# Transformer layer: causal grouped attention, quantised cross-attention and feed-forward

A Trainium2 kernel in raw Bass, and a series of changes to it. Each change is traced through the code, then its result is given.

The kernel normalises `x`, projects it into `qstack`, `kstack` and `vext` as float16 high and low parts, and runs causal attention over 16 groups `G`, eight key heads for each of two batches. For each group the tensor engine writes row scores to PSUM banks 3 and 4, the vector engine takes row maxima into `mt`, and these come back as extra rows of `qstack`, so that the transposed scores reach `exp` with the maximum already subtracted. The scalar engine writes the high part `ph` of the probabilities, the vector engine and GpSimd write the low part `pl`, and `values` multiplies them by `vext`, whose last column sums the denominator. The output projection, a quantised cross-attention with the context and a fixed-point feed-forward layer follow. All five engines run their own instruction streams, and named semaphores with running counts order every exchange.

## The inputs

The reference program's inputs, by name, type and shape:

~~~text
x: float32 [2, 512, 1024]
ctx_4096: float32 [2, 1024, 1024]
L0_attn_Wq: float32 [1024, 1024]
L0_attn_Wk: float32 [1024, 256]
L0_attn_Wv: float32 [1024, 256]
L0_attn_Wo: float32 [1024, 1024]
L0_xattn_x1_scale: float32 [1]
L0_xattn_x1_zp: float32 [1]
L0_xattn_x2_scale: float32 [1]
L0_xattn_x2_zp: float32 [1]
L0_ffn_weight: float32 [1024, 1024]
L0_ffn_bias: float32 [1024]
~~~

## The kernel

This version passes the check below. Parts that the changes do not touch are left out, as marked.

~~~python
from contextlib import ExitStack
import numpy as np
import concourse.bass as bass
import concourse.mybir as mybir
F32 = mybir.dt.float32
F16 = mybir.dt.float16
ALU = mybir.AluOpType
ACT = mybir.ActivationFunctionType
AX = mybir.AxisListType
P = 128
B, T, D = 2, 512, 1024
S2 = 1024
HEADS, KV, DH = 32, 8, 32
HG = HEADS // KV
HALF = DH // 2
KT = D // P
TT = T // P
NT = B * TT
NG = B * KV
VW = 2 * DH + 1
EPS = 1e-5
X_SCALE = 2.0 ** 6
W_SCALE = 2.0 ** 8
QK_SCALE = 2.0 ** 2
V_SCALE = 2.0 ** 4
P_LOG_SCALE = 12 * float(np.log(2.0))
M_UNIT = 2.0 ** 7
MASKED = -60000.0
EXP_SCALE = 1.0 / (QK_SCALE ** 2 * float(np.sqrt(DH)))
MAGIC = 1.5 * 2.0 ** 23
QMAX = 255.0
Q16MIN, Q16MAX, FRAC = -32768.0, 32767.0, 256.0
SEG = [0, 512, 1024, 896]
SCORES = 1280
QK_ROWS = 3 * DH
ST_ROWS = QK_ROWS + 2
def build(nc, x, ctx_in, wq, wk, wv, wo, s1, z1, s2, z2, ffn_w, ffn_b, rope_t, ident_t, half_t, out):
    x_tiles = x.rearrange("b (t p) d -> p (b t) d", p=P)
    out_tiles = out.rearrange("b (t p) d -> p (b t) d", p=P)
    ctx_tiles = ctx_in.rearrange("b (k p) n -> p (b k) n", p=P)
    ffn_tiles = ffn_w.rearrange("(n p) k -> p n k", p=P)
    w_src = [wk, wv] + [wq[:, 256 * c:256 * c + 256] for c in range(4)] + [wo[:, 256 * c:256 * c + 256] for c in range(4)]
    NCH = len(w_src)
    PERMUTED = [c == 0 or 2 <= c < 6 for c in range(NCH)]
    W_AT = np.cumsum([0] + [4 if p else 1 for p in PERMUTED]).tolist()
    with ExitStack() as es:
        def sb(name, shape, dt):
            return es.enter_context(nc.sbuf_tensor(name, shape, dt))
        def sem(name):
            return es.enter_context(nc.semaphore(name))
# ... lines 51 to 55 left out
        wo_reg = sb("wo_reg", [P, 2 * 8 * KT * P], F16)
        wo_sb = wo_reg[:, :].rearrange("p (s n k c) -> p s n k c", s=2, n=8, k=KT)
        ffT = wo_reg[:, :].rearrange("p (s k n) -> p s k n", s=2, k=KT)
        qstack = sb("qstack", [P, HEADS, T], F16)
        kreg = sb("kreg", [P, NG * T // 2], F32)
        kstack = kreg[:, :].bitcast(F16).rearrange("p (g t) -> p g t", g=NG)
        vext = sb("vext", [P, TT, NG, VW], F16)
        rope = sb("rope", [P, 2, T], F32)
        ident = sb("ident", [P, P], F32)
        halves = sb("halves", [P, 4, P], F16)
        ident_h, ident_m, mask_s, mask_st = (halves[:, i, :] for i in range(4))
        ones_h = sb("ones_h", [P, P], F16)
        s1reg = sb("s1reg", [P, 8192], F32)
        stat = sb("stat", [P, NT, 2, 6], F32)
        mv = sb("mv", [P, NT, 2], F32)
        rt = sb("rt", [P, 6, NT], F32)
        mt = sb("mt", [P, HG, TT], F32)
        mh = sb("mh", [P, 2, HG * TT], F16)
        mrow = sb("mrow", [2 * HG * TT, P], F16)
        rcp = sb("rcp", [P, 2, TT], F32)
# ... lines 76 to 106 left out
        ps = es.enter_context(nc.psum_tensor("ps", [P, 8, 512], F32))
        st_ps = ps[:, 0:3, :].rearrange("p a n -> p (a n)")
        PV, OT, FILL, FLAG = 5, 6, 7, 0
        def mt_ps(G):
            bank = PV if isinstance(G, int) and G == 0 else OT
            return ps[:, bank, :].bitcast(F16)[0:2 * HG * TT, 0:P]
        scr = nc.dram_tensor("rope_scratch", (NG + 4, HG, 2, HALF, 2, T), F16, kind="Internal").ap()
# ... lines 114 to 149 left out
        ft_done, ft_hi, ft_lo = sem("ft_done"), sem("ft_hi"), sem("ft_lo")
        xq_clip, xq_round = sem("xq_clip"), sem("xq_round")
        par_ready, xn_ready, bias_in = sem("par_ready"), sem("xn_ready"), sem("bias_in")
        acc_done, acc_scaled, out_clipped, out_scaled = sem("acc_done"), sem("acc_scaled"), sem("out_clipped"), sem("out_scaled")
        out_pool, out_dve = sem("out_pool"), sem("out_dve")
        out_written = [sem(f"out_written{i}") for i in range(4)]
        gram_done = sem("gram_done")
        peak_done, ind_ready, ind_sum, flag_ready = sem("peak_done"), sem("ind_ready"), sem("ind_sum"), sem("flag_ready")
        block = es.enter_context(nc.Block())
        def attention_c(body):
            for g in range(KV):
                body(g, g, g > 0, True)
        def attention_d(body):
            for g in range(KV):
                body(KV + g, g, True, g < KV - 1, g // 2, g % 2)
        def one(i):
            return bass.ds(i, 1)
        def load_weight(eng, c):
            for n in range(2):
                eng.dma_start(wst[:, c % 2, n, :, :],
                              w_src[c][:, P * n:P * n + P].rearrange("(k p) c -> p k c", p=P)).then_inc(w_in[c % 2], 16)
        def weight_parts(c, hl):
            reg, tile = (wkv, 2 * c) if c < 2 else (wq_sb, 2 * (c - 2)) if c < 6 else (wo_sb, 2 * (c - 6))
            src = wst[:, c % 2, :, :, :]
# ... lines 174 to 179 left out
        def ln_cols(i):
            return slice(*LN_STEPS[i])
        FIRST_SCORES = {(8, 0): (0,), (8, 1): (1,), (9, 0): (2, 3), (9, 1): (4,), (10, 0): (5, 6), (10, 1): (7,)}
        LN_STEPS = [(0, 2), (2, 4), (4, 6), (6, 8), (0, 4), (4, 6), (6, 8), (0, 4), (4, 8)]
        LN2, LN2_45, LN2_67, LN3, LN3_B1 = range(4, 9)
        def pl_count(G, j):
            return pl_done[j % 2], G * 2 + j // 2
        def two_banks(at):
            return ps[:, at:at + 2, :]
        def ctx_acc(t):
            return two_banks(4 if t < TT or t % 2 else 6)
        def ffn_acc(t):
            return two_banks(4 if t % 2 else 6)
        def fw_slot(i):
            return stage[:, i, :] if i < 4 else fw_tiles[:, i - 4, :] if i < 6 else extra if i == 6 else tmp[:, 0, :]
        FT_ORDER = [0, 1, 2, 3, 4, 5, 8, 6, 7, 9, 10, 11, 12, 13, 14, 15]
        def ft_units(tile):
            return 2 * FT_ORDER.index(tile) + 2
        def ft_bank(n):
            return 1 + n % 3
# ... lines 200 to 206 left out
        def half(h):
            return slice(512 * h, 512 * h + 512)
        def flat(ap):
            return ap.rearrange("p a n -> p (a n)")
        @block.sync
        def _(sp):
            for t in range(TT):
                sp.dma_start(xin[:, t, :], x_tiles[:, t, :]).then_inc(xin_in[t], 16)
            for c in range(2):
                load_weight(sp, c)
            sp.dma_start(rope[:, :, :], rope_t.rearrange("s p t -> p s t")).then_inc(const_in, 16)
            sp.dma_start(halves[:, :, :], half_t.rearrange("s p t -> p s t")).then_inc(const_in, 16)
            for i, v in enumerate((s1, s2, z1, z2)):
                sp.dma_start(qs[:, i:i + 1], v.rearrange("(a n) -> a n", a=1).broadcast_to([P, 1])).then_inc(par_in, 16)
            for t in range(TT):
                sp.wait_ge(xt_done, 2 * t + 2)
                sp.dma_start(xin[:, t, :], x_tiles[:, TT + t, :]).then_inc(xin_in[t], 16)
            def to_stack(n, to, slot, parts):
                def write(f):
                    sp.dma_start(scr[one(n), :, f, :, :, :].rearrange("a h i s t -> (a h) i (s t)"),
                                 xhl[64 * f:64 * f + 64, :, :]).then_inc(scr_written, 16)
                sp.wait_ge(rope_lo, n + 1)
# ... lines 229 to 233 left out
                for part, hl in enumerate(parts):
                    sp.dma_start(to[DH * part:DH * part + DH, bass.ds(slot, HG), :],
                                 scr[one(n), :, :, :, hl, :].rearrange("a h f i t -> (a f i) h t")).then_inc(stack_ready, 16)
            def k_stack(n):
                to_stack(n, kstack, HG * n, (0, 1, 0))
            def q_stack(n, g):
                to_stack(n, qstack, g * HG, (0, 0, 1))
# ... lines 241 to 244 left out
            def maxima(G, slot):
                sp.wait_ge(mrow_ready, G + 1)
                sp.dma_start(qstack[QK_ROWS:ST_ROWS, bass.ds(slot, HG), :], mrow[:, :]).then_inc(mrow_in, 16)
            maxima(0, 0)
            q_stack(10, 6)
            q_stack(11, 7)
            def body_c(G, g, tail, ahead):
                maxima(G + 1, (g + 1) * HG if not (isinstance(g, int) and g == KV - 1) else 0)
                q_stack(G + 12, g)
            attention_c(body_c)
            for u in range(2):
                sp.dma_start(xres[:, u, :], x_tiles[:, 0, 512 * u:512 * u + 512]).then_inc(xres_in[u], 16)
            def body_d(G, g, tail, ahead, p, u):
                if ahead:
                    maxima(G + 1, (g + 1) * HG)
                if not (isinstance(g, int) and g == 0):
                    sp.wait_ge(wo_added, g)
                    v = 1 - u
                    sp.dma_start(xres[:, v:v + 1, :], x_tiles[:, one(p + u), 512 * v:512 * v + 512]).then_inc(xres_in[v], 16)
                for e in range(2):
                    if not (isinstance(g, int) and g == 0):
                        sp.wait_ge(ctx_done, g * 2 + (e - 1))
                    sp.dma_start(ctx_st[:, e:e + 1, :], ctx_tiles[:, one(g * 2 + e), :]).then_inc(ctx_in[e], 16)
            sp.wait_ge(scr_written, 32 * (NG + 4))
            attention_d(body_d)
            def ffn_tile(i):
                sp.dma_start(fw_slot(i), ffn_tiles[:, i, :]).then_inc(stage_in[i], 16)
            def residual(c):
                sp.wait_ge(wo_added, c - 1)
                sp.dma_start(xres[:, c % 2, :], x_tiles[:, c // 2, 512 * (c % 2):512 * (c % 2) + 512]).then_inc(xres_in[c % 2], 16)
            def output_tile(t):
                sp.wait_ge(out_pool, t + 1)
                sp.dma_start(out_tiles[:, t, :], ffn_out[t % 4]).then_inc(out_written[t % 4], 16)
            sp.wait_ge(pv_done, 4 * NG)
            for i in range(4):
                ffn_tile(i)
            sp.dma_start(bqm, ffn_b.rearrange("(a n) -> a n", a=1).broadcast_to([P, D])).then_inc(bias_in, 16)
            residual(9)
            sp.wait_ge(ot_done, NG)
            for i in range(4, 7):
                ffn_tile(i)
# ... lines 286 to 298 left out
        def _(act):
            act.dma_start(ident[:, :], ident_t).then_inc(ident_in, 16)
            def rstd(i):
                act.wait_ge(var_ready, i + 1)
# ... lines 303 to 378 left out
            def exp(G, j):
                act.wait_ge(st_done, G * 4 + (j + 1))
                if not (isinstance(G, int) and G == 0 and j < 2):
                    act.wait_ge(*pl_count(G, j))
                nc.scalar.activation(ebuf[:, j % 2, :], st_ps[:, 0:SCORES], ACT.Exp, scale=EXP_SCALE,
                                     bias=P_LOG_SCALE).then_inc(e_done, 1)
            def p_high(G, j):
                act.wait_ge(e_done, G * 4 + (j + 1))
                if not (isinstance(G, int) and G == 0 and j < 2):
                    act.wait_ge(pv_done, G * 4 + (j - 1))
                nc.scalar.activation(ph[:, j % 2, :], ebuf[:, j % 2, :], ACT.Copy).then_inc(ph_done, 1)
            def pv_out(G, j):
                act.wait_ge(pv_done, G * 4 + (j + 1))
                if not (isinstance(G, int) and G == 0 and j < 2):
                    act.wait_ge(o_norm, G * 4 + (j - 1))
                nc.scalar.activation(pvs[:, j % 2, :, :], ps[:, PV, 0:TT * VW].rearrange("p (t c) -> p t c", t=TT),
                                     ACT.Copy).then_inc(pvs_done, 1)
            def ot_high(G):
                act.wait_ge(ot_done, G + 1)
                nc.scalar.activation(xT[:, 0, one(G), :], ps[:, OT:OT + 1, :], ACT.Copy).then_inc(ot_hi, 1)
            rope_high(10)
            max_row(0, True)
            rope_high(11)
            act.wait_ge(w_lo, W_AT[NCH])
            def ctx(i, e, visit):
                act.wait_ge(ctx_in[e], visit)
                nc.scalar.activation(ctx_st[:, e, :], ctx_st[:, e, :], ACT.Identity, scale=qs[:, 5:6],
                                     bias=qs[:, 3:4]).then_inc(ctx_affine, 1)
            def q_copy(G):
# ... lines 408 to 410 left out
                nc.scalar.activation(qtile, ps[:, FILL, :], ACT.Copy).then_inc(q_out, 1)
            def body(G, g, tail, ahead, p=None, u=None):
                context = p is not None and not (isinstance(g, int) and g == 0)
                exp(G, 0)
                p_high(G, 0)
                if tail:
                    pv_out(G - 1, 3)
                if context:
                    ctx(g * 2 - 2, 0, g * 16)
                exp(G, 1)
                p_high(G, 1)
                pv_out(G, 0)
                if tail:
                    ot_high(G - 1)
                exp(G, 2)
                p_high(G, 2)
                if ahead:
                    max_row(G + 1)
                pv_out(G, 1)
                if p is None:
                    q_copy(G)
                if context:
                    ctx(g * 2 - 1, 1, g * 16)
                exp(G, 3)
                p_high(G, 3)
                pv_out(G, 2)
            attention_c(body)
            act.wait_ge(par_ready, 1)
            attention_d(body)
            pv_out(NG - 1, 3)
            ot_high(NG - 1)
            def ln_apply(n):
                t = n % NT
                step = (LN3 + t // TT) if n >= NT else LN2 if t < TT else LN2_45 if t < 6 else LN2_67
                act.wait_ge(norm_ready, step + 1)
                if n == 0:
                    act.wait_ge(ctx_done, 16)
                if n >= NT + 2:
                    act.wait_ge(ft_done, ft_units(KT + n - NT - 2))
                elif n >= 2:
                    act.wait_ge(q1_done, n - 1)
                nc.scalar.activation(xn[:, n % 2, :], x1[:, t, :], ACT.Identity, scale=rt[:, 4, t:t + 1],
                                     bias=rt[:, 5, t:t + 1]).then_inc(ln_affine, 1)
            def q1_total(t):
                act.wait_ge(q1_done, t + 1)
                if t:
                    act.wait_ge(q1_sum, t)
                nc.scalar.activation(junk, q1[:, t % 2, :], ACT.Copy, accum_out=ra[:, 0, t:t + 1]).then_inc(q1_sum, 1)
            def q1t_copy(t):
                act.wait_ge(q1t_done, t + 1)
# ... lines 461 to 481 left out
            def out_scale(t):
                act.wait_ge(out_clipped, t + 1)
                nc.scalar.activation(ffn_out[t % 4], ffn_out[t % 4], ACT.Copy, scale=1.0 / FRAC).then_inc(out_scaled, 1)
# ... lines 485 to 545 left out
        def _(dve):
            steps = [0]
            def link(ins):
                steps[0] += 1
                ins.then_inc(dve_step, 1)
                dve.wait_ge(dve_step, steps[0])
# ... lines 552 to 568 left out
            def rstd(i, scale):
                c = ln_cols(i)
                nc.vector.tensor_scalar(rt[:, 0, c], mv[:, c, 1], EPS, None, ALU.add).then_inc(var_ready, 1)
                dve.wait_ge(std_ready, i + 1)
                link(nc.vector.reciprocal(rt[:, 2, c], rt[:, 1, c]))
# ... lines 574 to 583 left out
            def xt_low(t):
                for h in range(2):
                    dve.wait_ge(xt_hi, 2 * t + h + 1)
                    at = (slice(KT * (t // TT) + 4 * h, KT * (t // TT) + 4 * h + 4), slice(P * (t % TT), P * (t % TT) + P))
                    nc.vector.tensor_tensor(xT[:, 1, at[0], at[1]],
                                            ps[:, 2 * (t % 2) + h, :].rearrange("p (k n) -> p k n", k=4),
                                            xT[:, 0, at[0], at[1]], ALU.subtract).then_inc(xt_lo, 1)
            def weight_low(c):
                for n, ((dst, src), (high, _)) in enumerate(zip(weight_parts(c, 1), weight_parts(c, 0))):
                    dve.wait_ge(w_hi, W_AT[c] + n + 1)
                    nc.vector.scalar_tensor_tensor(dst, src, W_SCALE, high, ALU.mult, ALU.subtract).then_inc(w_lo, 1)
            def v_low(t):
                dve.wait_ge(v_hi, t + 1)
                nc.vector.scalar_tensor_tensor(vext[:, t % TT, KV * (t // TT):KV * (t // TT) + KV, DH:2 * DH],
                                               ps[:, 4 + t % 2, 0:256].rearrange("p (k d) -> p k d", k=KV),
                                               V_SCALE / (X_SCALE * W_SCALE), vext[:, t % TT, KV * (t // TT):KV * (t // TT) + KV, 0:DH],
                                               ALU.mult, ALU.subtract).then_inc(v_lo, 1)
            def rotate(n, tile, ready=None):
                dve.wait_ge(*(ready or (proj_done, n + 1)))
                if not (isinstance(n, int) and n == 0):
                    dve.wait_ge(rope_x, n)
                nc.vector.tensor_tensor(rt1, tile, rope[:, 0, :], ALU.mult)
                nc.vector.tensor_tensor(rt2[0:64, :], tile[64:128, :], rope[64:128, 1, :], ALU.mult)
                nc.vector.tensor_tensor(rt2[64:128, :], tile[0:64, :], rope[0:64, 1, :], ALU.mult).then_inc(rope_mul, 1)
            def scores_max(G, i):
                qt, hp = TT - 1 - i // 2, i % 2
                if not (isinstance(G, int) and G == 0) and i == 0:
                    dve.wait_ge(m_ready, G)
                for e in range(2):
                    dve.wait_ge(s_done, G * 16 + (2 * i + e + 1))
                    nc.vector.reduce_max(mt[:, 2 * hp + e, qt:qt + 1], ps[:, 3 + e, 0:P * (qt + 1)], AX.X).then_inc(s_max, 1)
            def split_max(G):
                dve.wait_ge(s_max, G * 16 + 16)
                if not (isinstance(G, int) and G == 0):
                    dve.wait_ge(mt_done, G)
                m = mt[:, :, :].rearrange("p h t -> p (h t)")
                nc.vector.tensor_scalar(mh[:, 0, :], m, 1.0 / M_UNIT, None, ALU.mult).then_inc(m_hi, 1)
                dve.wait_ge(m_hi, G + 1)
                nc.vector.scalar_tensor_tensor(mh[:, 1, :], m, 1.0 / M_UNIT, mh[:, 0, :], ALU.mult,
                                               ALU.subtract).then_inc(m_ready, 1)
# ... lines 624 to 628 left out
            def inverse_sum(G, j):
                dve.wait_ge(pvs_done, G * 4 + (j + 1))
                if not (isinstance(G, int) and G == 0 and j < 2):
                    dve.wait_ge(o_norm, G * 4 + (j - 1))
                nc.vector.reciprocal(rcp[:, j % 2, :], pvs[:, j % 2, :, 2 * DH]).then_inc(den_done, 1)
            def ot_low(G):
                dve.wait_ge(ot_hi, G + 1)
                nc.vector.tensor_tensor(xT[:, 1, one(G), :], ps[:, OT:OT + 1, :], xT[:, 0, one(G), :],
                                        ALU.subtract).then_inc(ot_lo, 1)
            def wo_add(c, slot, bank, visit):
                dve.wait_ge(wo_done, c + 1)
                dve.wait_ge(xres_in[slot], visit)
                nc.vector.scalar_tensor_tensor(x1[:, :, :].rearrange("p t (h n) -> p (t h) n", h=2)[:, one(c), :],
                                               ps[:, bank:bank + 1, :], 1.0 / (V_SCALE * W_SCALE),
                                               xres[:, slot:slot + 1, :], ALU.mult, ALU.add).then_inc(wo_added, 1)
            def rotate_b(n):
                rotate(n, ps[:, FILL - n % 2, :])
            def norms(i):
                for t in range(2 * i, 2 * i + 2):
                    dve.wait_ge(xin_in[t % TT], 16 * (t // TT + 1))
                    stats(t, xin[:, t % TT, :])
                rstd(i, X_SCALE)
            norms(0)
            norms(1)
            nc.vector.memset(ones_h[:, :], 1.0)
            xt_low(0)
            xt_low(1)
            weight_low(0)
            xt_low(2)
            xt_low(3)
            weight_low(1)
            norms(2)
            dve.wait_ge(const_in, 32)
            rotate_b(0)
            norms(3)
            rotate_b(1)
            for t in range(TT):
                v_low(t)
                xt_low(TT + t)
            for n in range(2, 4):
                weight_low(n)
                rotate_b(n)
# ... lines 671 to 684 left out
            def ctx(i, e):
                dve.wait_ge(ctx_affine, i + 1)
                nc.vector.tensor_scalar(ctx_st[:, e, :], ctx_st[:, e, :], MAGIC, MAGIC, ALU.add, ALU.max).then_inc(ctx_round, 1)
                dve.wait_ge(ctx_round, i + 1)
                nc.vector.tensor_scalar(q2[:, one(i), :], ctx_st[:, e:e + 1, :], MAGIC + QMAX, qs[:, 11:12], ALU.min,
                                        ALU.subtract).then_inc(ctx_done, 1)
            def attention(G, g, tail, ahead, context, late=lambda: None, middle=lambda: None):
                def ahead_max(*i):
                    for k in i if ahead else ():
                        scores_max(G + 1, k)
                ahead_max(0, 1)
                p_low(G, 0)
                if tail:
                    inverse_sum(G - 1, 3)
                ahead_max(2, 3)
                ahead_max(4)
                inverse_sum(G, 0)
                ahead_max(5)
                middle()
                if tail:
                    ot_low(G - 1)
                ahead_max(6, 7)
                if ahead:
                    split_max(G + 1)
                p_low(G, 2)
                inverse_sum(G, 1)
                late()
                if context:
                    dve.wait_ge(st_done, G * 4)
                    ctx(g * 2 - 2, 0)
                    ctx(g * 2 - 1, 1)
                inverse_sum(G, 2)
            def body_c(G, g, tail, ahead):
                attention(G, g, tail, ahead, False, late=lambda: rotate(G + 12, qtile, (q_out, G + 1)))
            def body_d(G, g, tail, ahead, p, u):
                later = not (isinstance(g, int) and g == 0)
                def previous_chunk():
                    wo_add(g - 1, 1 - u, FILL, (p + u) * 16)
                attention(G, g, tail, ahead, later, middle=previous_chunk if later else lambda: None)
            attention_c(body_c)
            attention_d(body_d)
            wo_add(7, 1, FILL, 64)
            inverse_sum(NG - 1, 3)
            ot_low(NG - 1)
            def q1_steps(t):
                a = xn[:, t % 2, :]
                dve.wait_ge(ln_affine, t + 1)
                nc.vector.tensor_scalar(a, a, MAGIC, MAGIC, ALU.add, ALU.max).then_inc(q1_round, 1)
                dve.wait_ge(q1_round, t + 1)
                if t >= 2:
# ... lines 735 to 741 left out
            def context_add(t):
                dve.wait_ge(xa_done, t + 1)
                dve.wait_ge(xa_prepared, t + 1)
                nc.vector.scalar_tensor_tensor(x1[:, t, :], flat(ctx_acc(t)), qs[:, 14:15], x1[:, t, :],
                                               ALU.mult, ALU.add).then_inc(xa_added, 1)
            def needs_low(b):
                dve.wait_ge(gram_done, b + 1)
                nc.vector.reduce_max(peak[:, b:b + 1], ps[:, FLAG, 0:P * (b + 1)], AX.X).then_inc(peak_done, 1)
                dve.wait_ge(peak_done, b + 1)
                nc.vector.tensor_scalar(ind[:, b:b + 1], peak[:, b:b + 1], 0.0, None, ALU.is_gt).then_inc(ind_ready, 1)
            def set_flag(b):
                dve.wait_ge(ind_sum, b + 1)
                nc.vector.tensor_copy(flag[:, b:b + 1], ps[:, FLAG, 256 + b:257 + b]).then_inc(flag_ready, 1)
            def clip_round(ap, scale, clip_sem, n, round_sem):
                nc.vector.tensor_scalar(ap, ap, scale, Q16MIN, ALU.mult, ALU.max).then_inc(clip_sem, 1)
                dve.wait_ge(clip_sem, n)
                return nc.vector.tensor_scalar(ap, ap, Q16MAX, MAGIC, ALU.min, ALU.add).then_inc(round_sem, 1)
            def bias_steps():
                dve.wait_ge(bias_in, 16)
# ... lines 761 to 763 left out
            def xq_steps(t):
                dve.wait_ge(ln_affine, NT + t + 1)
                nc.vector.tensor_scalar(xn[:, t % 2, :], xn[:, t % 2, :], Q16MIN, Q16MAX, ALU.max, ALU.min).then_inc(xq_clip, 1)
                dve.wait_ge(xq_clip, t + 1)
                nc.vector.tensor_scalar(xn[:, t % 2, :], xn[:, t % 2, :], MAGIC, None, ALU.add).then_inc(xq_round, 1)
            def ft_low(n):
                dve.wait_ge(ft_hi, n + 1)
                nc.vector.scalar_tensor_tensor(ft_dst(n, 1), ps[:, ft_bank(n), :].rearrange("p (k n) -> p k n", k=4), MAGIC,
                                               ft_dst(n, 0), ALU.subtract, ALU.subtract).then_inc(ft_lo, 1)
            def layer_out(t):
# ... lines 774 to 776 left out
                link(nc.vector.scalar_tensor_tensor(a, a, MAGIC + Q16MAX, bqm, ALU.min, ALU.add))
                nc.vector.tensor_scalar(a, a, Q16MIN, Q16MAX, ALU.max, ALU.min).then_inc(out_clipped, 1)
            def layer_out_half(h):
                t = NT - 1
# ... lines 781 to 785 left out
                nc.vector.scalar_tensor_tensor(a, a, 1.0 / FRAC, x1[:, t, half(h)],
                                               ALU.mult, ALU.add).then_inc(out_dve, 1)
            def weight_round(i):
                dve.wait_ge(stage_in[i], 16)
                clip_round(fw_slot(i), FRAC, fw_clip, i + 1, fw_round)
            def output_add(c):
                wo_add(c, c % 2, FILL - c % 2, 16 * (c // 2 + 1))
# ... lines 793 to 883 left out
        def _(pool):
            nc.gpsimd.memset(vext[:, :, :, 2 * DH:VW], 1.0).then_inc(setup, 1)
            pool.wait_ge(setup, 1)
            nc.gpsimd.memset(kstack[QK_ROWS:ST_ROWS, :, :], -M_UNIT).then_inc(setup, 1)
            pool.wait_ge(setup, 2)
            def rotated_b(n):
                if n:
                    pool.wait_ge(rope_lo, n)
                pool.wait_ge(rope_mul, n + 1)
                nc.gpsimd.tensor_tensor(rx, rt1, rt2, ALU.add).then_inc(rope_x, 1)
                pool.wait_ge(rope_hi, n + 1)
                nc.gpsimd.tensor_tensor(xhl[:, 1, :], rx, xhl[:, 0, :], ALU.subtract).then_inc(rope_lo, 1)
            for n in range(12):
                rotated_b(n)
            def rotated(n):
                pool.wait_ge(rope_mul, n + 1)
                pool.wait_ge(scr_written, n * 32)
                nc.gpsimd.tensor_tensor(xhl[:, 0, :], rt1, rt2, ALU.add).then_inc(rope_hi, 1)
                pool.wait_ge(rope_lo, n)
                nc.gpsimd.tensor_tensor(rx, rt1, rt2, ALU.add).then_inc(rope_x, 1)
                pool.wait_ge(rope_x, n + 1)
                nc.gpsimd.tensor_tensor(xhl[:, 1, :], rx, xhl[:, 0, :], ALU.subtract).then_inc(rope_lo, 1)
            def head_out(G, j):
                pool.wait_ge(den_done, G * 4 + (j + 1))
                if not (isinstance(G, int) and G == 0 and j == 0):
                    pool.wait_ge(o_norm, G * 4 + j)
                nc.gpsimd.tensor_tensor(osum, pvs[:, j % 2, :, 0:DH], pvs[:, j % 2, :, DH:2 * DH], ALU.add).then_inc(o_sum, 1)
                pool.wait_ge(o_sum, G * 4 + (j + 1))
                if j == 0 and not (isinstance(G, int) and G == 0):
                    pool.wait_ge(ot_done, G)
                nc.gpsimd.tensor_tensor(ogrp[:, :, DH * j:DH * j + DH], osum,
                                        rcp[:, j % 2, :].unsqueeze(2).broadcast_to([P, TT, DH]), ALU.mult).then_inc(o_norm, 1)
            def p_low(G, j):
                pool.wait_ge(ph_done, G * 4 + (j + 1))
                if not (isinstance(G, int) and G == 0 and j < 2):
                    pool.wait_ge(pv_done, G * 4 + (j - 1))
                nc.gpsimd.tensor_tensor(pl[:, j % 2, :], ebuf[:, j % 2, :], ph[:, j % 2, :], ALU.subtract).then_inc(pl_done[1], 1)
            def body(G, g, tail, ahead, p=None, u=None):
                if tail:
                    head_out(G - 1, 3)
                p_low(G, 1)
                head_out(G, 0)
                head_out(G, 1)
                p_low(G, 3)
                head_out(G, 2)
                if p is None:
                    rotated(G + 12)
            attention_c(body)
            attention_d(body)
            head_out(NG - 1, 3)
            steps = [0]
            def link(ins):
                steps[0] += 1
                ins.then_inc(pool_step, 1)
                pool.wait_ge(pool_step, steps[0])
            def corrections(t):
                pool.wait_ge(q1_sum, t + 1)
                link(nc.gpsimd.tensor_tensor(ra[:, 1, t:t + 1], ra[:, 0, t:t + 1], qs[:, 16:17], ALU.mult))
                pool.wait_ge(ln_affine, t + 1)
                link(nc.gpsimd.tensor_tensor(x1[:, t, :], x1[:, t, :], ra[:, 1, t:t + 1].broadcast_to([P, D]), ALU.subtract))
                pool.wait_ge(cb_out, t // TT + 1)
                nc.gpsimd.tensor_tensor(x1[:, t, :], x1[:, t, :], cbz[:, t // TT, :], ALU.subtract).then_inc(xa_prepared, 1)
            def residual_add(t):
                pool.wait_ge(out_scaled, t + 1)
                nc.gpsimd.tensor_tensor(ffn_out[t % 4], ffn_out[t % 4], x1[:, t, :], ALU.add).then_inc(out_pool, 1)
            def weight_round(i):
                w = fw_slot(i)
                pool.wait_ge(stage_in[i], 16)
                link(nc.gpsimd.tensor_scalar(w, w, FRAC, Q16MIN, ALU.mult, ALU.max))
                nc.gpsimd.tensor_scalar(w, w, Q16MAX, MAGIC, ALU.min, ALU.add).then_inc(fw_pool, 1)
            for t in range(NT):
                if t == 6:
# ... lines 956 to 961 left out
        def _(pe):
# ... lines 963 to 972 left out
            PAIRS = ((0, 0), (0, 1), (1, 0))
# ... lines 974 to 994 left out
            def v_tile(t):
                pe.wait_ge(w_lo, W_AT[2])
                if t >= 2:
                    pe.wait_ge(v_lo, t - 1)
                for k in range(KT):
                    for n, (xs, ws) in enumerate(PAIRS):
                        last = mm(ps[:, 4 + t % 2, 0:256], xT[:, xs, KT * (t // TT) + k, P * (t % TT):P * (t % TT) + P],
                                  wkv[:, ws, 2:4, k, :], start=(k == 0 and n == 0), stop=(k == KT - 1 and n == 2))
                last.then_inc(v_done, 1)
            def scores(G, slot, i):
                qt, hp = TT - 1 - i // 2, i % 2
                if i == 0:
                    pe.wait_ge(stack_ready, G * 48 + 240)
                for e in range(2):
                    if not (isinstance(G, int) and G == 0 and i == 0):
                        pe.wait_ge(s_max, G * 16 + (2 * i + e - 1))
                    mm(ps[:, 3 + e, 0:P * (qt + 1)], qstack[0:QK_ROWS, one(slot + (2 * hp + e)), P * qt:P * qt + P],
                       kstack[0:QK_ROWS, one(G), 0:P * (qt + 1)], start=True, stop=False)
                    mm(ps[:, 3 + e, P * qt:P * (qt + 1)], ident_m, mask_s, start=False, stop=True).then_inc(s_done, 1)
            def max_transpose(G):
                pe.wait_ge(m_ready, G + 1)
                if isinstance(G, int) and G == 1:
                    pe.wait_ge(rope_mul, 12)
                if not (isinstance(G, int) and G < 2):
                    pe.wait_ge(ot_lo, G - 1)
                nc.tensor.transpose(mt_ps(G), mh[:, :, :].rearrange("p s n -> p (s n)"), ident_h).then_inc(mt_done, 1)
            def scores_t(G, slot, j):
                if j == 0:
# ... lines 1023 to 1031 left out
            def values(G, j):
                low, before = pl_count(G, j)
                pe.wait_ge(low, before + 1)
                if not (isinstance(G, int) and G == 0 and j == 0):
                    pe.wait_ge(pvs_done, G * 4 + j)
                for qt in range(TT):
                    for k in range(qt + 1):
                        at = SEG[k] + P * (qt - k)
                        for n, part in enumerate((ph, pl)):
                            last = mm(ps[:, PV, VW * qt:VW * qt + VW], part[:, j % 2, at:at + P],
                                      vext[:, k, one(G), :], start=(k == 0 and n == 0), stop=(k == qt and n == 1))
                last.then_inc(pv_done, 1)
            def out_transpose(G):
                pe.wait_ge(o_norm, G * 4 + 4)
                pe.wait_ge(mrow_ready, (G + 2 if not isinstance(G, int) else min(G + 2, NG)))
                for qt in range(TT):
                    last = nc.tensor.transpose(ps[:, OT, P * qt:P * qt + P], ogrp[:, qt, :], ident[:, :])
# ... lines 1049 to 1054 left out
            for t in range(TT):
                v_tile(t)
                xt(TT + t)
            pe.wait_ge(xt_lo, 2 * NT)
            for n in range(2, 4):
                k_tile(n)
            for t in range(TT, NT):
                v_tile(t)
            pe.wait_ge(setup, 2)
            pe.wait_ge(const_in, 32)
            pe.wait_ge(v_lo, NT)
            for n in range(4, 12):
                pe.wait_ge(w_lo, W_AT[2 + (n - 4) // 2 + 1])
                pe.wait_ge(rope_mul, n - 1)
                for half in range(2):
                    last = project(ps[:, FILL - n % 2, :], lambda s, k: wq_sb[:, s, n - 4, k, :], 0, range(4 * half, 4 * half + 4))
                    if half == 1:
                        last.then_inc(proj_done, 1)
                    for i in FIRST_SCORES.get((n, half), ()):
# ... lines 1074 to 1076 left out
            def attention(G, g, tail, ahead, filler):
                last_g = isinstance(g, int) and g == KV - 1
                slot, nxt = g * HG, (0 if last_g else (g + 1) * HG)
                def ahead_scores(i):
                    if ahead:
                        scores(G + 1, nxt, i)
                scores_t(G, slot, 0)
                filler(0)
                ahead_scores(0)
                filler(1)
                ahead_scores(1)
                if tail:
                    values(G - 1, 3)
                scores_t(G, slot, 1)
                ahead_scores(2)
                filler(2)
                ahead_scores(3)
                filler(3)
                values(G, 0)
                ahead_scores(4)
                if tail:
                    out_transpose(G - 1)
                ahead_scores(5)
                scores_t(G, slot, 2)
                ahead_scores(6)
                filler(4)
                ahead_scores(7)
                values(G, 1)
                if ahead:
                    max_transpose(G + 1)
                filler(5)
                scores_t(G, slot, 3)
                filler(6)
                filler(7)
                values(G, 2)
            def q_project(g, ks):
                return project(ps[:, FILL:FILL + 1, :], lambda s, k: wq_sb[:, s, one(g), k, :], 1, ks)
            def body_c(G, g, tail, ahead):
                def filler(part):
                    if part < 6:
                        last = q_project(g, (part + 2,))
                        if part == 5:
                            last.then_inc(proj_done, 1)
                    elif not (isinstance(g, int) and g == KV - 1):
                        if part == 6:
                            pe.wait_ge(q_out, G + 1)
                        q_project(g + 1, (part - 6,))
                attention(G, g, tail, ahead, filler)
            def output(bank, b, t, h, ks):
                for k in ks:
                    for n, (os, ws) in enumerate(PAIRS):
                        last = mm(ps[:, bank, :], xT[:, os, KT * b + k, t], wo_sb[:, ws, 4 * h:4 * h + 4, k, :],
                                  start=(k == 0 and n == 0), stop=(k == KT - 1 and n == 2))
                return last
            def body_d(G, g, tail, ahead, p, u):
                def filler(part):
                    k = (part + 4) % 8
                    if part >= 4:
                        if part == 4:
                            pe.wait_ge(ot_lo, KV)
                            pe.wait_ge(q_out, KV)
                            if not (isinstance(g, int) and g == 0):
                                pe.wait_ge(wo_added, g)
                        output(FILL, 0, bass.ds(p * P, P), u, (k,))
                    elif not (isinstance(g, int) and g == 0):
                        last = output(FILL, 0, bass.ds((p + (u - 1)) * P, P), 1 - u, (k,))
                        if part == 3:
                            last.then_inc(wo_done, 1)
                attention(G, g, tail, ahead, filler)
            pe.wait_ge(rope_mul, 11)
            q_project(0, range(0, 2))
            attention_c(body_c)
            attention_d(body_d)
            output(FILL, 0, slice(T - P, T), 1, range(4, 8)).then_inc(wo_done, 1)
            values(NG - 1, 3)
            def q1t(t):
                pe.wait_ge(q1_done, t + 1)
                if t:
                    pe.wait_ge(q1t_out, t)
                for k in range(KT):
                    last = nc.tensor.transpose(ps[:, 0, :].bitcast(F16)[:, P * k:P * k + P],
                                               q1[:, t % 2, P * k:P * k + P], ident_h)
                last.then_inc(q1t_done, 1)
            def column_sums(b):
# ... lines 1161 to 1163 left out
                else:
                    pe.wait_ge(s_max, 16 * NG)
                    pe.wait_ge(pvs_done, 4 * NG)
                for h in range(2):
                    for k in range(KT):
# ... lines 1169 to 1200 left out
            def xqt(t):
                pe.wait_ge(xq_round, t + 1)
                ft(KT + t, xn[:, t % 2, :])
            def gram(b, low, last=False):
                for k in range(KT):
                    g = mm(ps[:, FLAG, P * b:P * b + P], low(k), low(k), start=(gram_steps[b] == 0 and k == 0),
# ... lines 1207 to 1320 left out
def rope_tables():
    inv = 1.0 / 500000.0 ** (np.arange(0, DH, 2, dtype=np.float32) / np.float32(DH))
    freqs = np.arange(T, dtype=np.float32)[:, None] * inv.astype(np.float32)[None, :]
    cos, sin = np.cos(freqs).T, np.sin(freqs).T
    c = np.float32(QK_SCALE / (X_SCALE * W_SCALE))
    out = np.zeros((2, 2, HG, HALF, T), np.float32)
    out[0] = cos * c
    out[1, 0] = sin * c
    out[1, 1] = -sin * c
    return out.reshape(2, P, T)
def constant_halves():
    eye = np.eye(P, dtype=np.float16)
    row, col = np.arange(P)[:, None], np.arange(P)[None, :]
    return np.stack([eye, eye * np.float16(M_UNIT), np.where(col > row, MASKED, 0.0).astype(np.float16),
                     np.where(row > col, MASKED, 0.0).astype(np.float16)])
INPUTS = ["x", "ctx_4096", "L0_attn_Wq", "L0_attn_Wk", "L0_attn_Wv", "L0_attn_Wo", "L0_xattn_x1_scale",
          "L0_xattn_x1_zp", "L0_xattn_x2_scale", "L0_xattn_x2_zp", "L0_ffn_weight", "L0_ffn_bias"]
def kernel(**inputs):
    import concourse.bacc as bacc
    from concourse.bass_utils import run_bass_kernel_spmd
    nc = bacc.Bacc("TRN2", target_bir_lowering=False, num_devices=1)
    arrays = {name: np.ascontiguousarray(inputs[name]) for name in INPUTS}
    arrays["rope"] = rope_tables()
    arrays["identity"] = np.eye(P, dtype=np.float32)
    arrays["halves"] = constant_halves()
    aps = [nc.dram_tensor("in_" + n, a.shape, mybir.dt.from_np(a.dtype), kind="ExternalInput").ap() for n, a in arrays.items()]
    out = nc.dram_tensor("out", (B, T, D), F32, kind="ExternalOutput").ap()
    build(nc, *aps, out)
    r = run_bass_kernel_spmd(nc, [{"in_" + n: a for n, a in arrays.items()}], core_ids=[0])
    return r.results[0]["out"]
~~~

## The check

Each version is built for the chip and then run in the instruction-level simulator with its race detector on. The run must end, and the outputs must be finite and agree with the reference within bounds. A version can fail by a data race (a PSUM bank conflict among them), a semaphore race, a deadlock, NaN or inf, wrong values, a read of memory that it has not written, or a refusal by the build. The simulator fills memory that was never written with NaN and refuses most reads of bytes that still belong to an earlier tile.

## Change 1, to the kernel above

This one passes the check and is taken as given; a later change starts from it.

~~~diff
--- before.py
+++ after.py
@@ -4,6 +4,7 @@
 import concourse.mybir as mybir
 F32 = mybir.dt.float32
 F16 = mybir.dt.float16
+BF16 = mybir.dt.bfloat16
 ALU = mybir.AluOpType
 ACT = mybir.ActivationFunctionType
 AX = mybir.AxisListType
@@ -26,6 +27,7 @@
 P_LOG_SCALE = 12 * float(np.log(2.0))
 M_UNIT = 2.0 ** 7
 MASKED = -60000.0
+LOWEST = -3.0e38
 EXP_SCALE = 1.0 / (QK_SCALE ** 2 * float(np.sqrt(DH)))
 MAGIC = 1.5 * 2.0 ** 23
 QMAX = 255.0
@@ -34,7 +36,7 @@
 SCORES = 1280
 QK_ROWS = 3 * DH
 ST_ROWS = QK_ROWS + 2
-def build(nc, x, ctx_in, wq, wk, wv, wo, s1, z1, s2, z2, ffn_w, ffn_b, rope_t, ident_t, half_t, out):
+def build(nc, x, ctx_in, wq, wk, wv, wo, s1, z1, s2, z2, ffn_w, ffn_b, rope_t, ident_t, half_t, causal_t, out):
     x_tiles = x.rearrange("b (t p) d -> p (b t) d", p=P)
     out_tiles = out.rearrange("b (t p) d -> p (b t) d", p=P)
     ctx_tiles = ctx_in.rearrange("b (k p) n -> p (b k) n", p=P)
@@ -62,8 +64,9 @@
         vext = sb("vext", [P, TT, NG, VW], F16)
         rope = sb("rope", [P, 2, T], F32)
         ident = sb("ident", [P, P], F32)
-        halves = sb("halves", [P, 4, P], F16)
-        ident_h, ident_m, mask_s, mask_st = (halves[:, i, :] for i in range(4))
+        halves = sb("halves", [P, 3, P], F16)
+        ident_h, ident_m, mask_st = (halves[:, i, :] for i in range(3))
+        causal = sb("causal", [P, T], BF16)
         ones_h = sb("ones_h", [P, P], F16)
         s1reg = sb("s1reg", [P, 8192], F32)
         stat = sb("stat", [P, NT, 2, 6], F32)
@@ -216,6 +219,7 @@
                 load_weight(sp, c)
             sp.dma_start(rope[:, :, :], rope_t.rearrange("s p t -> p s t")).then_inc(const_in, 16)
             sp.dma_start(halves[:, :, :], half_t.rearrange("s p t -> p s t")).then_inc(const_in, 16)
+            sp.dma_start(causal[:, :], causal_t).then_inc(const_in, 16)
             for i, v in enumerate((s1, s2, z1, z2)):
                 sp.dma_start(qs[:, i:i + 1], v.rearrange("(a n) -> a n", a=1).broadcast_to([P, 1])).then_inc(par_in, 16)
             for t in range(TT):
@@ -658,7 +662,7 @@
             xt_low(3)
             weight_low(1)
             norms(2)
-            dve.wait_ge(const_in, 32)
+            dve.wait_ge(const_in, 48)
             rotate_b(0)
             norms(3)
             rotate_b(1)
@@ -1009,8 +1013,7 @@
                     if not (isinstance(G, int) and G == 0 and i == 0):
                         pe.wait_ge(s_max, G * 16 + (2 * i + e - 1))
                     mm(ps[:, 3 + e, 0:P * (qt + 1)], qstack[0:QK_ROWS, one(slot + (2 * hp + e)), P * qt:P * qt + P],
-                       kstack[0:QK_ROWS, one(G), 0:P * (qt + 1)], start=True, stop=False)
-                    mm(ps[:, 3 + e, P * qt:P * (qt + 1)], ident_m, mask_s, start=False, stop=True).then_inc(s_done, 1)
+                       kstack[0:QK_ROWS, one(G), 0:P * (qt + 1)], start=True, stop=True).then_inc(s_done, 1)
             def max_transpose(G):
                 pe.wait_ge(m_ready, G + 1)
                 if isinstance(G, int) and G == 1:
@@ -1061,7 +1064,7 @@
             for t in range(TT, NT):
                 v_tile(t)
             pe.wait_ge(setup, 2)
-            pe.wait_ge(const_in, 32)
+            pe.wait_ge(const_in, 48)
             pe.wait_ge(v_lo, NT)
             for n in range(4, 12):
                 pe.wait_ge(w_lo, W_AT[2 + (n - 4) // 2 + 1])
@@ -1331,18 +1334,22 @@
 def constant_halves():
     eye = np.eye(P, dtype=np.float16)
     row, col = np.arange(P)[:, None], np.arange(P)[None, :]
-    return np.stack([eye, eye * np.float16(M_UNIT), np.where(col > row, MASKED, 0.0).astype(np.float16),
-                     np.where(row > col, MASKED, 0.0).astype(np.float16)])
+    return np.stack([eye, eye * np.float16(M_UNIT), np.where(row > col, MASKED, 0.0).astype(np.float16)])
+def causal_rows():
+    out = np.zeros((P, T), mybir.dt.np(BF16))
+    out[:, T - P:] = np.where(np.arange(P)[None, :] > np.arange(P)[:, None], LOWEST, 0.0)
+    return out
 INPUTS = ["x", "ctx_4096", "L0_attn_Wq", "L0_attn_Wk", "L0_attn_Wv", "L0_attn_Wo", "L0_xattn_x1_scale",
           "L0_xattn_x1_zp", "L0_xattn_x2_scale", "L0_xattn_x2_zp", "L0_ffn_weight", "L0_ffn_bias"]
 def kernel(**inputs):
     import concourse.bacc as bacc
     from concourse.bass_utils import run_bass_kernel_spmd
-    nc = bacc.Bacc("TRN2", target_bir_lowering=False, num_devices=1)
+    nc = bacc.Bacc("TRN2", target_bir_lowering=False, num_devices=1, dynamic_dma_scratch_size=1024)
     arrays = {name: np.ascontiguousarray(inputs[name]) for name in INPUTS}
     arrays["rope"] = rope_tables()
     arrays["identity"] = np.eye(P, dtype=np.float32)
     arrays["halves"] = constant_halves()
+    arrays["causal"] = causal_rows()
     aps = [nc.dram_tensor("in_" + n, a.shape, mybir.dt.from_np(a.dtype), kind="ExternalInput").ap() for n, a in arrays.items()]
     out = nc.dram_tensor("out", (B, T, D), F32, kind="ExternalOutput").ap()
     build(nc, *aps, out)
~~~

## Change 2, to the kernel above

~~~diff
--- before.py
+++ after.py
@@ -156,12 +156,19 @@
         gram_done = sem("gram_done")
         peak_done, ind_ready, ind_sum, flag_ready = sem("peak_done"), sem("ind_ready"), sem("ind_sum"), sem("flag_ready")
         block = es.enter_context(nc.Block())
-        def attention_c(body):
-            for g in range(KV):
-                body(g, g, g > 0, True)
-        def attention_d(body):
-            for g in range(KV):
-                body(KV + g, g, True, g < KV - 1, g // 2, g % 2)
+        def attention_c(eng, body):
+            body(0, 0, False, True)
+            with eng.Fori(1, KV - 1) as g:
+                body(g, g, True, True)
+            body(KV - 1, KV - 1, True, True)
+        def attention_d(eng, body):
+            body(KV, 0, True, True, 0, 0)
+            body(KV + 1, 1, True, True, 0, 1)
+            with eng.Fori(1, KV // 2 - 1) as p:
+                for u in range(2):
+                    body(p * 2 + (KV + u), p * 2 + u, True, True, p, u)
+            body(NG - 2, KV - 2, True, True, KV // 2 - 1, 0)
+            body(NG - 1, KV - 1, True, False, KV // 2 - 1, 1)
         def one(i):
             return bass.ds(i, 1)
         def load_weight(eng, c):
@@ -251,7 +258,7 @@
             def body_c(G, g, tail, ahead):
                 maxima(G + 1, (g + 1) * HG if not (isinstance(g, int) and g == KV - 1) else 0)
                 q_stack(G + 12, g)
-            attention_c(body_c)
+            attention_c(sp, body_c)
             for u in range(2):
                 sp.dma_start(xres[:, u, :], x_tiles[:, 0, 512 * u:512 * u + 512]).then_inc(xres_in[u], 16)
             def body_d(G, g, tail, ahead, p, u):
@@ -266,7 +273,7 @@
                         sp.wait_ge(ctx_done, g * 2 + (e - 1))
                     sp.dma_start(ctx_st[:, e:e + 1, :], ctx_tiles[:, one(g * 2 + e), :]).then_inc(ctx_in[e], 16)
             sp.wait_ge(scr_written, 32 * (NG + 4))
-            attention_d(body_d)
+            attention_d(sp, body_d)
             def ffn_tile(i):
                 sp.dma_start(fw_slot(i), ffn_tiles[:, i, :]).then_inc(stage_in[i], 16)
             def residual(c):
@@ -434,9 +441,9 @@
                 exp(G, 3)
                 p_high(G, 3)
                 pv_out(G, 2)
-            attention_c(body)
+            attention_c(act, body)
             act.wait_ge(par_ready, 1)
-            attention_d(body)
+            attention_d(act, body)
             pv_out(NG - 1, 3)
             ot_high(NG - 1)
             def ln_apply(n):
@@ -721,8 +728,8 @@
                 def previous_chunk():
                     wo_add(g - 1, 1 - u, FILL, (p + u) * 16)
                 attention(G, g, tail, ahead, later, middle=previous_chunk if later else lambda: None)
-            attention_c(body_c)
-            attention_d(body_d)
+            attention_c(dve, body_c)
+            attention_d(dve, body_d)
             wo_add(7, 1, FILL, 64)
             inverse_sum(NG - 1, 3)
             ot_low(NG - 1)
@@ -928,8 +935,8 @@
                 head_out(G, 2)
                 if p is None:
                     rotated(G + 12)
-            attention_c(body)
-            attention_d(body)
+            attention_c(pool, body)
+            attention_d(pool, body)
             head_out(NG - 1, 3)
             steps = [0]
             def link(ins):
@@ -1145,8 +1152,8 @@
                 attention(G, g, tail, ahead, filler)
             pe.wait_ge(rope_mul, 11)
             q_project(0, range(0, 2))
-            attention_c(body_c)
-            attention_d(body_d)
+            attention_c(pe, body_c)
+            attention_d(pe, body_d)
             output(FILL, 0, slice(T - P, T), 1, range(4, 8)).then_inc(wo_done, 1)
             values(NG - 1, 3)
             def q1t(t):
~~~

`attention_c` and `attention_d` now take the engine and run their middle iterations in `Fori` loops, with the first and last iterations written out. Two things are to be checked: whether every `isinstance` special case on `G` or `g` falls in a written-out iteration, and whether each semaphore wait and slice computed from a loop register equals its unrolled value on all five engines.

The printed `isinstance` tests single out `G` of 0 or 1 and `g` of 0 or `KV - 1`. `attention_c` writes out 0 and 7 around a loop over 1 to 6; `attention_d` writes out 0, 1, 6 and 7 around `p` = 1, 2 with `u` = 0, 1, which is `g` = 2 to 5. `max_transpose(1)` is called from the written-out body 0. The first trip passes `G - 1` = 0 in a register to `pv_out`, `inverse_sum`, `head_out` and `values`, but with `j` = 3, where tests for `j < 2` or `j == 0` are false anyway. `out_transpose` takes `G + 2`, at most 14 in a loop, so `min(G + 2, NG)` gives the same.

With `g` = 2`p` + `u`, the arguments `p` and `u` equal `g // 2` and `g % 2`. Waits such as `G * 16 + (2 * i + e - 1)` and `(p + u) * 16` are linear, and slices go through `one(G)` or `bass.ds`. Indices `j`, `u`, `e` and `qt` stay Python integers, so banks and semaphores stay fixed. `sp`, `act`, `dve`, `pool` and `pe` each run 16 bodies.

Verdict: it passes the check.

Result: the version passed the check.

## Change 3, on top of change 1

~~~diff
--- before.py
+++ after.py
@@ -615,7 +615,9 @@
                     dve.wait_ge(m_ready, G)
                 for e in range(2):
                     dve.wait_ge(s_done, G * 16 + (2 * i + e + 1))
-                    nc.vector.reduce_max(mt[:, 2 * hp + e, qt:qt + 1], ps[:, 3 + e, 0:P * (qt + 1)], AX.X).then_inc(s_max, 1)
+                    n = P * (qt + 1)
+                    nc.vector.tensor_tensor_reduce(ps[:, 3 + e, 0:n], ps[:, 3 + e, 0:n], causal[:, T - n:T], 1.0, LOWEST, ALU.add,
+                                                   ALU.max, mt[:, 2 * hp + e, qt:qt + 1]).then_inc(s_max, 1)
             def split_max(G):
                 dve.wait_ge(s_max, G * 16 + 16)
                 if not (isinstance(G, int) and G == 0):
~~~

In `scores_max`, `reduce_max` becomes a `tensor_tensor_reduce` that adds a slice of `causal`, writes the sum back to `ps[:, 3 + e, 0:n]` and puts the maximum in `mt`. Two things are to be checked: whether `causal[:, T - n:T]` lines its masked columns up with the diagonal block for every `qt`, and whether the PSUM write is complete before the next `scores` matmul writes that bank.

`causal_rows` puts `LOWEST` in the last 128 of 512 columns where column exceeds row, and zero elsewhere. With `n` = 128, 256, 384 or 512, `causal[:, T - n:T]` always ends at column 512, so its last 128 columns meet `P * qt` to `n`, the diagonal block, and the earlier ones are zero. -3.0e38 is finite in bfloat16 and so is the sum in float32. Every row keeps its diagonal key, so `mt` gets a real score. `dve.wait_ge(const_in, 48)` covers all three loads first. One input lies in PSUM and one in SBUF.

`.then_inc(s_max, 1)` sits on the instruction that writes the bank; the Trainium skill, page "PSUM — Partial Sum Buffer", says such an update fires on completion and that VectorE's queue is strict FIFO. Number the matmuls of a group m = 2`i` + `e`. Matmul m reuses the bank of reduction m - 2 and waits for `s_max` at `G * 16` + m - 1, which counts reductions 0 to m - 2. At m = 0 the wait is 16`G` - 1, which covers reduction 14 of the preceding group, the last one in bank 3. `start=True` then overwrites the masked sum.

Verdict: it passes the check.

Result: the version passed the check.

## Change 4, on top of change 3

~~~diff
--- before.py
+++ after.py
@@ -616,7 +616,7 @@
                 for e in range(2):
                     dve.wait_ge(s_done, G * 16 + (2 * i + e + 1))
                     n = P * (qt + 1)
-                    nc.vector.tensor_tensor_reduce(ps[:, 3 + e, 0:n], ps[:, 3 + e, 0:n], causal[:, T - n:T], 1.0, LOWEST, ALU.add,
+                    nc.vector.tensor_tensor_reduce(junk[:, 0:n], ps[:, 3 + e, 0:n], causal[:, T - n:T], 1.0, LOWEST, ALU.add,
                                                    ALU.max, mt[:, 2 * hp + e, qt:qt + 1]).then_inc(s_max, 1)
             def split_max(G):
                 dve.wait_ge(s_max, G * 16 + 16)
~~~

The elementwise output of `tensor_tensor_reduce` in `scores_max` goes to `junk[:, 0:n]` instead of back to `ps[:, 3 + e, 0:n]`. Two things are to be checked: whether the bytes of `junk` belong to no buffer in use while `scores_max` runs, and whether successive writes of `junk`, by `scores_max` and later by `q1_total`, are ordered by semaphores.

The printed lines name `junk` in one other place, the output of the activation in `q1_total`. The line that gives it its bytes is not printed, so the first place is left aside; the second decides.

At `i` = 0, `qt` is 3, and both `e` = 0 and `e` = 1 write all of `junk[:, 0:512]`. The version it starts from wrote alternating banks, `3 + e`. Between the two writes stands only `dve.wait_ge(s_done, G * 16 + (2 * i + e + 1))`, and matmuls raise `s_done`. For `G` = 0 and `i` = 0 those matmuls skip their `s_max` wait, so a count of 2 says nothing about the first reduction. Later, matmul m = 2`i` + `e` waits for m - 1 reductions, which orders reduction m after m - 2 and not after m - 1.

The Trainium skill, page "VectorE: DVE Perf Modes", says the gap between consecutive Vector operations is no data-visibility fence. The pair is an unordered write after write. No printed line reads `junk`, so no printed result depends on the order; the race detector's rule is broken all the same.

Verdict: it fails with a data race.

Result: the version failed with a data race.

~~~text
RaceCondition: Single-core race (core 0)
WRITE(wkv) without proper synchronization with prior op WRITE(wkv) which is DVE instruction #138, but this WRITE is only synchronized with DVE instructions through #132.
Prior Instruction I-1713 : DVE TENSOR_TENSOR_REDUCE_ADD_MAX wait:S[s_done]>=1 out=[dt.float16@wkv_set+4096:[[8192, 128], [1, 512]], dt.float32@mt_set+3:[[16, 128], [1, 1]]] in=[dt.float32@ps_set+1536:[[4096, 128], [1, 512]], dt.bfloat16@causal_set:[[512, 128], [1, 512]], -300000000000000000000000000000000000000, 1] isa_opcode=174 verify=True op_name=TENSOR_TENSOR_REDUCE_ADD_MAX rd1_en=True subdim=0 shape=CustomDveShape.TTSS imm2=0.0 row=1 perf_max=0 stateful=False 
[cut]
~~~
